# A change to a kernel

A Trainium2 kernel in Tile for eight cores. Each change is traced through the code before it is run; then its result is given, and at the end why.

## The inputs

From the reference program:

~~~python
kernel_name = 'mk_decoder_postln_d1_seqx_r4_0f22d7'
~~~

The reference program's inputs, by name, type and shape, before any split over the cores:

~~~text
x: bfloat16 [4, 512, 512]
ctx_2048: bfloat16 [4, 512, 512]
L0_attn_conv_w: bfloat16 [8192, 1, 4]
L0_attn_w_qkv: bfloat16 [512, 8192]
L0_attn_w_z: bfloat16 [512, 4096]
L0_attn_w_b: bfloat16 [512, 32]
L0_attn_w_a: bfloat16 [512, 32]
L0_attn_w_out: bfloat16 [4096, 512]
L0_attn_dt_bias: bfloat16 [32]
L0_attn_A_log: bfloat16 [32]
L0_attn_norm_w: bfloat16 [128]
L0_xattn_w: bfloat16 [512]
L0_xattn_u: bfloat16 [512]
L0_ffn_A: bfloat16 [64, 16, 512]
L0_ffn_B: bfloat16 [64, 512, 16]
L0_ffn_W: bfloat16 [512, 512]
L0_ffn_bias: bfloat16 [512]
~~~

## The kernel

This version passes the check below. Parts that the changes do not touch are left out, as marked.

~~~python
import numpy as np
import ml_dtypes
import concourse.bass as bass
from concourse import mybir
from concourse.libnrt import (
    PhysicalAddress,
    get_dma_mask_from_physical,
    logical_to_physical_core_id,
)
BF = mybir.dt.bfloat16
F = mybir.dt.float32
ACT = mybir.ActivationFunctionType
OP = mybir.AluOpType
AX = mybir.AxisListType.X
HV, HK = 16, 8
NCH = 4
GCLAMP = -88.0
MASKNEG = -30000.0
PAIRS = ("core_a", "core_b")
def input_shard_spec():
    return {
        "x": (PAIRS, None, None),
# ... lines 23 to 32 left out
def _consts():
    p = np.arange(128)
    ident = np.eye(128, dtype=np.float32)
    l1 = np.zeros((128, 4, 16), np.float32)
    for j in range(4):
        l1[(p // 16) == 2 * j + 1, j, :] = -1.0
    l2 = np.zeros((128, 2, 32), np.float32)
    for j in range(2):
        l2[(p // 32) == 2 * j + 1, j, :] = -1.0
    sel = np.zeros((128, 16), np.float32)
    for q in range(3):
        for h in range(16):
            sel[32 * q + h, h] = 1.0
    maske = np.where(p[None, :] >= p[:, None], 0.0, MASKNEG).astype(np.float32)
    cb = np.concatenate([ident, l1.reshape(128, 64), l2.reshape(128, 64), sel, maske], axis=1)
    cols = np.zeros((128, 8), np.float32)
    cols[:, 0] = 1e-6
    cols[:, 1] = 1e-5
    cols[:, 2] = -0.5
    cols[:, 4:6] = 1.0
    cols[32:48, 4] = -1.0
    cols[:, 3] = 1.0
    eye16 = np.tile(np.eye(16, dtype=np.float32).reshape(1, 256), (128, 1))
    cf = np.concatenate([ident, cols, eye16], axis=1)
    return cb.astype(ml_dtypes.bfloat16), cf
def _bc(ap, shape):
    return ap.to_broadcast(shape)
def kernel(tc, ins, outs):
    nc = tc.nc
    V, S, G, T, SY = nc.vector, nc.scalar, nc.gpsimd, nc.tensor, nc.sync
# ... lines 63 to 67 left out
    scr1 = [nc.dram_tensor(f"scr1{i}", [128, 2, 16, 16], BF) for i in range(2)]
    scrT = [nc.dram_tensor(f"scrT{i}", [128, 2, 16, 16], BF) for i in range(2)]
    scrU = [nc.dram_tensor(f"scrU{i}", [128, 2, 16, 16], BF) for i in range(2)]
    par_sy = SY.partition_id() % 2
    par_v = V.partition_id() % 2
    from contextlib import ExitStack, nullcontext
    es = ExitStack()
    P = es.enter_context(tc.sbuf_pool(name="pers", bufs=1))
    W = es.enter_context(tc.sbuf_pool(name="phW", bufs=3))
    ea = ExitStack()
    A = ea.enter_context(tc.sbuf_pool(name="phA", bufs=1))
    pools = [ea.enter_context(tc.psum_pool(name="psA", bufs=2)), {"mm": 2, "cv": 1, "tr": 2, "lv": 3}]
    def psum(tag, dt=F, shape=(128, 512)):
        return pools[0].tile(list(shape), dt, name=f"ps_{tag}", tag=tag, bufs=pools[1][tag])
    cb = P.tile([128, 128 + 64 + 64 + 16 + 128], BF, name="cb")
    cf = P.tile([128, 128 + 8 + 256], F, name="cf")
    xn = P.tile([128, 4, 512], BF, name="xn")
    xT = P.tile([128, 4, 512], BF, name="xT")
    cwn = A.tile([32, 512], BF, name="cwn")
    cw = ins["L0_attn_conv_w"]
    xv = x_in[0].rearrange("(t p) d -> p t d", p=128)
    SY.dma_start(out=xn[:, 0:2, :], in_=xv[:, 0:2, :])
    S.dma_start(out=cb[:], in_=cb_d[:, :])
    SY.dma_start(out=xn[:, 2:4, :], in_=xv[:, 2:4, :])
    for t0, n, off in ((0, 8, 0), (8, 8, 2048), (16, 16, 4096)):
        SY.dma_start(
            out=cwn[t0:t0 + n, :],
            in_=cw[bass.ds(par_sy * (n * 128) + off, n * 128), 0, :].rearrange("(t p) j -> t (p j)", p=128),
        )
    wab = A.tile([128, 4, 48], BF, name="wab")
# ... lines 98 to 100 left out
    hcol = A.tile([48, 2], BF, name="hcol")
    V.memset(hcol[:], 0.0)
    S.dma_start(out=hcol[0:16, 0:1], in_=ins["L0_attn_dt_bias"].rearrange("(p o) -> p o", o=1))
    S.dma_start(out=hcol[0:16, 1:2], in_=ins["L0_attn_A_log"].rearrange("(p o) -> p o", o=1))
    S.dma_start(out=cf[:], in_=cf_d[:, :])
    ident = cb[:, 0:128]
    m1 = cb[:, 128:192].rearrange("p (b c) -> p b c", b=4)
    m2 = cb[:, 192:256].rearrange("p (b c) -> p b c", b=2)
    sel3 = cb[:, 256:272]
    identf = cf[:, 0:128]
    maskb = cb[:, 272:400]
    eye16 = cf[:, 136:392].rearrange("p (a b) -> p a b", a=16)
    wview = wqkv.rearrange("(k p) n -> p k n", p=128)
    zview = ins["L0_attn_w_z"].rearrange("(k p) n -> p k n", p=128)
    oview = ins["L0_attn_w_out"].rearrange("(h p) n -> p h n", p=128)
    def load_w(view, off):
        w = W.tile([128, 4, 512], BF, name="wch", tag="wch")
        SY.dma_start(out=w[:], in_=view[:, :, bass.ds(off, 512)] if not isinstance(off, int) else view[:, :, off:off + 512])
        return w
    wk = [load_w(wview, par_sy * 1024 + 2048)]
    wk.append(load_w(wview, par_sy * 1024 + (2048 + 512)))
    wq = [load_w(wview, par_sy * 1024 + g * 512) for g in range(2)]
    Kn = P.tile([128, 8, 4, 128], BF, name="Kn")
    Qdec = P.tile([128, 16, 4, 128], BF, name="Qdec")
    AT = P.tile([128, 16, 4, 128], BF, name="AT")
    U = P.tile([128, 16, 4, 128], BF, name="U")
    dgV = P.tile([128, 16, 4, 128], BF, name="dgV")
    preV = P.tile([128, 4, 4, 131], BF, name="preV")
    vs = [P.tile([128, 16, 128], BF, name="vs0"), None]
    zsb = [P.tile([128, 16, 128], BF, name="zs0"), None]
    G.memset(preV[:, :, :, 0:3], 0.0)
    M = P.tile([128, 16, 4, 128], BF, name="MW")
    E = A.tile([128, 16, 4, 128], BF, name="E")
    WT = M
    eGc = P.tile([128, 16, 4], F, name="eGc")
    nEG = P.tile([128, 4, 16], F, name="nEG")
    pEG = P.tile([128, 4, 16], F, name="pEG")
    KTc = P.tile([128, 4, 16], F, name="KTc")
    Vn = None
    epsq = P.tile([128, 4, 8], F, name="epsq")
    mh = P.tile([128, 16], F, name="mh")
    V.memset(mh[:], -0.5)
    def rsqrt_pool(dst, src, shape):
        mv_ = _bc(mh[:, 0:1], shape) if len(shape) == 2 else _bc(mh[:, 0:1].unsqueeze(2), shape)
        G.tensor_tensor(out=dst, in0=src, in1=mv_, op=OP.pow)
    R2 = ea.enter_context(tc.sbuf_pool(name="phR", bufs=2))
    KT = A.tile([128, 8, 4, 128], BF, name="KT")
    Tm = A.tile([128, 16, 4, 128], BF, name="Tm")
    colH = A.tile([128, 3, 4, 16], F, name="colH")
    wcv = A.tile([128, 4, 32], BF, name="wcv")
    pre = [A.tile([128, 515], BF, name=f"pre{i}") for i in range(3)]
# ... lines 152 to 154 left out
    for j in range(4):
        T.transpose(ps[:, j * 32:(j + 1) * 32], cwn[:, j::4], ident[0:32, 0:32])
    V.tensor_copy(wcv[:].rearrange("p j t -> p (j t)"), ps[:, 0:128])
    dgK = [R2.tile([128, 4, 128], BF, name="dgk", tag="dg", bufs=7) for _ in range(8)]
    def build_diag(eng, d, tile_idx):
        eng.tensor_tensor(out=d, in0=_bc(ident.unsqueeze(1), [128, 4, 128]),
                          in1=_bc(wcv[:, :, tile_idx:tile_idx + 1], [128, 4, 128]), op=OP.mult)
    for kh in range(8):
        build_diag(V if kh % 2 else G, dgK[kh][:], 8 + kh)
    for k in range(4):
        ps = psum("tr", BF)
        for t in range(4):
            T.transpose(ps[:, t * 128:(t + 1) * 128], xn[:, t, k * 128:(k + 1) * 128], ident)
        (S.copy if k % 2 else V.tensor_copy)(xT[:, k, :], ps[:])
    eg = ExitStack()
    GP = eg.enter_context(tc.sbuf_pool(name="phG", bufs=1))
    hc = GP.tile([48, 4], F, name="hc")
    V.tensor_copy(hc[:, 0:2], hcol[:])
    S.activation(out=hc[0:16, 2:3], in_=hc[0:16, 1:2], func=ACT.Exp)
    V.tensor_scalar(out=hc[0:16, 3:4], in0=hc[0:16, 2:3], scalar1=-1.0, scalar2=None, op0=OP.mult)
    rmask = GP.tile([16, 512], F, name="rmask")
    V.memset(rmask[:], 1.0)
    V.memset(rmask[:, ::128], 0.0)
    G3 = GP.tile([80, 512], BF, name="G3")
    G.memset(G3[:], 0.0)
    ps = psum("mm")
    for k in range(4):
        T.matmul(ps[0:48, :], wab[:, k, :], xT[:, k, :], start=(k == 0), stop=(k == 3))
    sp = GP.tile([48, 512], F, name="sp")
    S.activation(out=sp[:], in_=ps[0:48, :], func=ACT.Softplus, scale=cf[0:48, 132:133], bias=hc[:, 0:1])
    gt = GP.tile([16, 512], F, name="gt")
    V.tensor_scalar(out=gt[:], in0=sp[0:16, :], scalar1=hc[0:16, 3:4], scalar2=GCLAMP, op0=OP.mult, op1=OP.max)
    Gr = GP.tile([16, 512], F, name="Gr")
    V.tensor_tensor_scan(out=Gr[:], data0=rmask[:], data1=gt[:], initial=0.0, op0=OP.mult, op1=OP.add)
    r1 = GP.tile([16, 512], F, name="r1")
    r2 = GP.tile([16, 512], F, name="r2")
    mid = GP.tile([16, 512], BF, name="mid")
    Gc = GP.tile([16, 4, 128], F, name="Gc")
# ... lines 193 to 195 left out
    V.tensor_tensor(out=r1[:], in0=Gr[:], in1=G3[0:16, :], op=OP.subtract)
    V.tensor_copy(mid[:], r1[:])
    V.tensor_copy(G3[32:48, :], mid[:])
    V.tensor_tensor(out=r2[:], in0=r1[:], in1=mid[:], op=OP.subtract)
# ... lines 200 to 206 left out
    V.scalar_tensor_tensor(out=colH[:, 0, :, :].rearrange("p c h -> p (c h)"), in0=psb[:, 0:64], scalar=-1.0,
                           in1=colH[:, 1, :, :].rearrange("p c h -> p (c h)"), op0=OP.mult, op1=OP.subtract)
    npre = [0]
    def after(ins):
        return tc.issue_after(ins.ins) if ins is not None else nullcontext()
    def proj_conv(w, j, d, dst, behind=None):
        ps = psum("mm")
        for k in range(4):
            T.matmul(ps[:], w[:, k, j * 128:(j + 1) * 128], xT[:, k, :], start=(k == 0), stop=(k == 3))
        pr = pre[npre[0] % 3]
        (S.copy if npre[0] % 2 else V.tensor_copy)(pr[:, 3:515], ps[:])
        npre[0] += 1
        pc = psum("cv")
        for c in range(4):
            for q in range(4):
                T.matmul(pc[:, c * 128:(c + 1) * 128], pr[:, c * 128 + q:c * 128 + q + 128], d[:, q, :],
                         start=(q == 0), stop=(q == 3))
        with after(behind):
            return S.activation(out=dst, in_=pc[:].rearrange("p (c t) -> p c t", c=4), func=ACT.Silu)
    def sumsq(dst, src, init):
        for c in range(4):
            jk = R2.tile([128, 128], BF, name="jk", tag="jk", bufs=2)
            V.tensor_tensor_reduce(out=jk[:], in0=src[:, c, :], in1=src[:, c, :], scale=1.0, scalar=init,
                                   op0=OP.mult, op1=OP.add, accum_out=dst[:, c:c + 1])
    ssk = A.tile([128, 8, 4], F, name="ssk")
    rsk = A.tile([128, 8, 4], F, name="rsk")
    ssq = A.tile([128, 8, 4], F, name="ssqq")
    for kh in range(8):
        last_silu = proj_conv(wk[kh // 4], kh % 4, dgK[kh], Kn[:, kh, :, :])
        sumsq(ssk[:, kh, :], Kn[:, kh, :, :], 1e-6)
        rsqrt_pool(rsk[:, kh, :], ssk[:, kh, :], [128, 4])
        V.tensor_tensor(out=Kn[:, kh, :, :], in0=Kn[:, kh, :, :],
                        in1=_bc(rsk[:, kh, :].unsqueeze(2), [128, 4, 128]), op=OP.mult)
    G.memset(U[:], 0.0)
    G.memset(Tm[:], 0.0)
    last_exp = None
    with after(last_silu):
        S.activation(out=nEG[:], in_=colH[:, 1, :, :], func=ACT.Exp)
    V.tensor_copy(pEG[:], nEG[:])
    V.tensor_scalar(out=nEG[:], in0=nEG[:], scalar1=-1.0, scalar2=None, op0=OP.mult)
    g3c = GP.tile([80, 16, 4], BF, name="g3c")
    V.tensor_tensor(out=g3c[:], in0=_bc(sel3[0:80, :].unsqueeze(2), [80, 16, 4]),
                    in1=_bc(G3[:, 127::128].unsqueeze(1), [80, 16, 4]), op=OP.mult)
    on80 = GP.tile([80, 128], BF, name="on80")
    V.memset(on80[:], 1.0)
    ps = psum("tr")
    T.matmul(ps[:, 0:64], on80[:], g3c[:].rearrange("p h c -> p (h c)"), start=True, stop=True)
    with after(last_silu):
        S.activation(out=eGc[:].rearrange("p h c -> p (h c)"), in_=ps[:, 0:64], func=ACT.Exp)
    L = None
    for kh in range(8):
        for h in (2 * kh, 2 * kh + 1):
            ps = psum("lv")
            T.matmul(ps[:], _bc(sel3[0:80, h:h + 1], [80, 128]), G3[:], start=True, stop=False)
# ... lines 261 to 273 left out
        V.tensor_tensor(out=M[:, sl, :, :].rearrange("p h c t -> p h (c t)"),
                        in0=_bc(pk[:].unsqueeze(1), [128, 2, 512]),
                        in1=E[:, sl, :, :].rearrange("p h c t -> p h (c t)"), op=OP.mult)
# ... lines 277 to 283 left out
    V.tensor_tensor(out=Gcm[:], in0=_bc(G4[:, :, 127:128], [16, 4, 128]), in1=G4, op=OP.subtract)
# ... lines 285 to 287 left out
    V.tensor_tensor(out=colH[:, 2, :, :].rearrange("p c h -> p (c h)"), in0=colH[:, 0, :, :].rearrange("p c h -> p (c h)"),
                    in1=colH[:, 1, :, :].rearrange("p c h -> p (c h)"), op=OP.add)
    V.tensor_tensor(out=colH[:, 2, :, :].rearrange("p c h -> p (c h)"), in0=ps[:, 0:64],
                    in1=colH[:, 2, :, :].rearrange("p c h -> p (c h)"), op=OP.add)
# ... lines 292 to 294 left out
    L = ea.enter_context(tc.sbuf_pool(name="phL", bufs=1, reuse_waits="tile"))
    for hf in range(2):
        Mb = L.tile([128, 2, 16, 16], BF, name="Mb", tag="Mb", bufs=2)
        SY.dma_start(out=Mb[:], in_=scr1[hf][:])
        T32 = L.tile([128, 2, 16, 16], F, name="T32", tag="T32", bufs=1)
        tmp = L.tile([128, 2, 16, 16], F, name="tmp", tag="tmp", bufs=1)
        G.tensor_copy(T32[:], _bc(eye16.unsqueeze(1), [128, 2, 16, 16]))
        for j in range(15):
            n, m = 15 - j, j + 1
            tv = tmp[:, :, 0:n, 0:m]
            V.tensor_tensor(out=tv, in0=_bc(Mb[:, :, j, j + 1:16].unsqueeze(3), [128, 2, n, m]),
                            in1=_bc(T32[:, :, j, 0:m].unsqueeze(2), [128, 2, n, m]), op=OP.mult)
            V.tensor_tensor(out=T32[:, :, j + 1:16, 0:m], in0=T32[:, :, j + 1:16, 0:m], in1=tv, op=OP.subtract)
        Tb = L.tile([128, 2, 16, 16], BF, name="Tb", tag="Tb", bufs=2)
        Ub = L.tile([128, 2, 16, 16], BF, name="Ub", tag="Ub", bufs=2)
        V.tensor_copy(Tb[:], T32[:])
        V.tensor_copy(Ub[:], T32[:].rearrange("p c i j -> p c j i"))
        SY.dma_start(out=scrT[hf][:], in_=Tb[:])
        SY.dma_start(out=scrU[hf][:], in_=Ub[:])
        for dram, full in ((scrT, Tm), (scrU, U)):
            dv = dram[hf][:].rearrange("(k h a) c s t -> k s (h a c) t", k=8, h=8)
            for k in range(8):
                b = slice(16 * k, 16 * k + 16)
                SY.dma_start(out=full[b, 8 * hf:8 * hf + 8, :, b].rearrange("p h c t -> p (h c) t"), in_=dv[k])
    for kh in range(8):
        Qn = R2.tile([128, 4, 128], BF, name="Qn", tag="Qn", bufs=2)
        dq = R2.tile([128, 4, 128], BF, name="dgq", tag="dg", bufs=7)
        build_diag(G, dq[:], kh)
        proj_conv(wq[kh // 4], kh % 4, dq, Qn[:], last_exp)
        sumsq(ssq[:, kh, :], Qn[:], 0.0)
        QT = R2.tile([128, 4, 128], BF, name="QT", tag="QT", bufs=2)
        ps = psum("tr", BF)
        for c in range(4):
            T.transpose(ps[:, c * 128:(c + 1) * 128], Qn[:, c, :], ident)
        S.copy(QT[:], ps[:].rearrange("p (c t) -> p c t", c=4))
        pq = psum("lv")
        for c in range(4):
            T.matmul(pq[:, c * 128:(c + 1) * 128], KT[:, kh, c, :], QT[:, c, :], start=True, stop=True)
        sl = slice(2 * kh, 2 * kh + 2)
        V.tensor_tensor(out=AT[:, sl, :, :].rearrange("p h c t -> p h (c t)"),
                        in0=_bc(pq[:].unsqueeze(1), [128, 2, 512]),
                        in1=E[:, sl, :, :].rearrange("p h c t -> p h (c t)"), op=OP.mult)
        for h in (2 * kh, 2 * kh + 1):
            qd = R2.tile([128, 3, 128], BF, name="qd", tag="qd", bufs=2)
            (V if h % 2 else G).tensor_tensor(out=qd[:], in0=Qn[:, 1:4, :], in1=_bc(pEG[:, 1:4, h:h + 1], [128, 3, 128]), op=OP.mult)
            ps = psum("tr", BF)
            for c in range(3):
                T.transpose(ps[:, c * 128:(c + 1) * 128], qd[:, c, :], ident)
            S.copy(Qdec[:, h, 1:4, :], ps[:, 0:384].rearrange("p (c t) -> p c t", c=3))
    V.tensor_scalar(out=epsq[:], in0=ssq[:].rearrange("p k c -> p c k"), scalar1=1.28e-4, scalar2=1.28e-10, op0=OP.mult, op1=OP.add)
    Zb = [[L.tile([128, 8, 128], BF, name=f"z{l}{i}") for i in range(2)] for l in range(3)]
    for l in range(3):
        for zt in Zb[l]:
            G.memset(zt[:], 0.0)
    for g in range(8):
        sl = slice(2 * g, 2 * g + 2)
        Kd = R2.tile([128, 2, 3, 128], BF, name="Kd", tag="Kd", bufs=2)
        G.tensor_tensor(out=Kd[:], in0=_bc(Kn[:, g:g + 1, 1:4, :], [128, 2, 3, 128]),
                        in1=_bc(nEG[:, 1:4, sl].rearrange("p c h -> p h c").unsqueeze(3), [128, 2, 3, 128]), op=OP.mult)
        Mg = M[:, sl, :, :].rearrange("p h c t -> p (h c) t")
        Tg = Tm[:, sl, :, :].rearrange("p h c t -> p (h c) t")
        Ug = U[:, sl, :, :].rearrange("p h c t -> p (h c) t")
        for l, b in ((0, 16), (1, 32), (2, 64)):
            nb = 64 // b
            Z = Zb[l][g % 2]
            first = lambda ap: ap.rearrange("p u (n two b) -> p u n two b", n=nb, two=2)[:, :, :, 0, :]
            second = lambda ap: ap.rearrange("p u (n two b) -> p u n two b", n=nb, two=2)[:, :, :, 1, :]
            out4 = lambda ps_: ps_[:].rearrange("p (u n b) -> p u n b", u=8, n=nb)
            pz = psum("lv")
            for u in range(8):
                T.matmul(pz[:, u * 64:(u + 1) * 64].rearrange("p (n b) -> p n b", n=nb), Mg[:, u, :],
                         first(Tg)[:, u], start=True, stop=True)
            if l == 2:
                S.activation(out=Z[64:128, :, 0:64], in_=pz[64:128, :].rearrange("p (u b) -> p u b", u=8),
# ... lines 369 to 379 left out
            if l == 0:
                V.tensor_tensor(out=first(Tg), in0=out4(pt), in1=first(Tg), op=OP.add)
                V.tensor_tensor(out=second(Ug), in0=out4(pu), in1=second(Ug), op=OP.add)
            elif l == 1:
                for n in range(2):
                    o = 64 * n
                    S.copy(Tg[o + 32:o + 64, :, o:o + 32], out4(pt)[o + 32:o + 64, :, n, :])
                    S.copy(Ug[o:o + 32, :, o + 32:o + 64], out4(pu)[o:o + 32, :, n, :])
            else:
                S.copy(Ug[0:64, :, 64:128], out4(pu)[0:64, :, 0, :])
        for r in range(2):
            h = 2 * g + r
            pw = psum("tr")
            for c in range(1, 4):
                T.matmul(pw[:, (c - 1) * 128:c * 128], Kd[:, r, c - 1, :], U[:, h, c, :], start=True, stop=True)
            S.copy(WT[:, h, 1:4, :], pw[:, 0:384].rearrange("p (c t) -> p c t", c=3))
    for h in range(16):
        build_diag(G, dgV[:, h, :, :], 16 + h)
    def v_chunk(c, behind=None):
        vt = vs[c % 2]
        for g in range(4):
            w = load_w(wview, par_sy * 2048 + (4096 + g * 512))
            ps = psum("mm")
            for j in range(4):
                for k in range(4):
                    T.matmul(ps[:, j * 128:(j + 1) * 128], w[:, k, j * 128:(j + 1) * 128],
                             xT[:, k, c * 128:(c + 1) * 128], start=(k == 0), stop=(k == 3))
            pv = preV[:, g, :, :]
            if c:
                V.tensor_copy(pv[:, :, 0:3], pv[:, :, 128:131])
            (S.copy if g % 2 else V.tensor_copy)(pv[:, :, 3:131], ps[:].rearrange("p (j t) -> p j t", j=4))
            pc = psum("cv")
            for j in range(4):
                for q in range(4):
                    T.matmul(pc[:, j * 128:(j + 1) * 128], pv[:, j, q:q + 128], dgV[:, 4 * g + j, q, :],
                             start=(q == 0), stop=(q == 3))
            with after(behind):
                S.activation(out=vt[:, 4 * g:4 * g + 4, :], in_=pc[:].rearrange("p (j t) -> p j t", j=4), func=ACT.Silu)
        return vt
    def z_chunk(c):
        zs = zsb[c % 2]
        for g in range(4):
            w = load_w(zview, g * 512)
            ps = psum("mm")
            for k in range(4):
                T.matmul(ps[:], xT[:, k, c * 128:(c + 1) * 128], w[:, k, :], start=(k == 0), stop=(k == 3))
            S.activation(out=zs[:, g * 4:(g + 1) * 4, :], in_=ps[:].rearrange("p (h d) -> p h d", h=4), func=ACT.Silu)
        return zs
# ... lines 428 to 431 left out
    with ExitStack() as eb:
        pools[:] = [eb.enter_context(tc.psum_pool(name="psB", bufs=2)), {"mm": 2, "cv": 1, "ac": 2, "tr": 1, "lv": 2}]
        B1 = eb.enter_context(tc.sbuf_pool(name="phB", bufs=1, reuse_waits="tile"))
        B2 = eb.enter_context(tc.sbuf_pool(name="phB2", bufs=2, reuse_waits="tile"))
        nw = B1.tile([128, 1], BF, name="nw")
        SY.dma_start(out=nw[:], in_=ins["L0_attn_norm_w"].rearrange("(p o) -> p o", o=1))
        nwf = B1.tile([128, 1], F, name="nwf")
        V.tensor_copy(nwf[:], nw[:])
        uwn = B1.tile([128, 2, 2], BF, name="uwn")
        SY.dma_start(out=uwn[:, 0, :], in_=ins["L0_xattn_w"].rearrange("(i p) -> p i", p=128))
        SY.dma_start(out=uwn[:, 1, :], in_=ins["L0_xattn_u"].rearrange("(i p) -> p i", p=128))
        uw = B1.tile([128, 2, 2], F, name="uw")
        V.tensor_copy(uw[:], uwn[:])
        cx = B2.tile([128, 4, 256], BF, name="cx", tag="stage")
        SY.dma_start(out=cx[:], in_=ins["ctx_2048"][0].rearrange("(t p) d -> p t d", p=128))
        vT = B1.tile([128, 2, 512], BF, name="vT")
        bias = B1.tile([1, 512], BF, name="bias")
        SY.dma_start(out=bias[:], in_=ins["L0_ffn_bias"].rearrange("(o j) -> o j", o=1))
        ones = B1.tile([1, 128], BF, name="ones")
        V.memset(ones[:], 1.0)
        aT = B1.tile([128, 4, 1024], BF, name="aT")
        Bt = B1.tile([128, 8, 512], BF, name="Bt")
        wT = B1.tile([128, 4, 512], BF, name="wT")
        def vT_prep():
            for i in range(2):
                ps = psum("tr", BF)
                for t in range(4):
                    T.transpose(ps[:, t * 128:(t + 1) * 128], cx[:, t, i * 128:(i + 1) * 128], ident)
                V.tensor_copy(vT[:, i, :], ps[:])
        def ffn_prep():
            aview = ins["L0_ffn_A"].rearrange("a r h -> (a r) h").rearrange("(k p) h -> p k h", p=128)
            bview = ins["L0_ffn_B"].rearrange("a (q p) r -> q p a r", p=128)
            for half in range(2):
                An = B2.tile([128, 4, 512], BF, name="An", tag="stage")
# ... lines 466 to 471 left out
            for half in range(2):
                Bn = B2.tile([128, 2, 64, 16], BF, name="Bn", tag="stage")
                for q in range(2):
                    SY.dma_start(out=Bn[:, q, :, :], in_=bview[half * 2 + q])
                for q in range(2):
                    for kg in range(2):
                        ps = psum("tr", BF)
                        for k in range(4):
                            T.transpose(ps[:, k * 128:(k + 1) * 128],
                                        Bn[:, q, (kg * 4 + k) * 8:(kg * 4 + k + 1) * 8, :].rearrange("p a r -> p (a r)"), ident)
                        o = (half * 2 + q) * 128
                        (S.copy if kg else V.tensor_copy)(Bt[:, kg * 4:kg * 4 + 4, o:o + 128], ps[:].rearrange("p (k t) -> p k t", k=4))
            Wn = B2.tile([128, 4, 512], BF, name="Wn", tag="stage")
            SY.dma_start(out=Wn[:], in_=ins["L0_ffn_W"].rearrange("(k p) h -> p k h", p=128))
            for k in range(4):
                ps = psum("tr", BF)
                for q in range(4):
                    T.transpose(ps[:, q * 128:(q + 1) * 128], Wn[:, q, k * 128:(k + 1) * 128], ident)
                (S.copy if k % 2 else V.tensor_copy)(wT[:, k, :], ps[:])
        recv = [B1.tile([128, 512], BF, name=f"recv{c}") for c in range(4)]
        part = [B2.tile([128, 512], BF, name=f"part{c}", tag="part", bufs=1) for c in range(4)]
        sx = [B1.tile([128, 2, 2, 256], F, name=f"sx{g}") for g in range(2)]
        sown = [B1.tile([128, 2, 256], F, name=f"sown{g}") for g in range(2)]
        fin = [nc.dram_tensor(f"fin{g}", [8, 128, 512], BF) for g in range(2)]
        fo = [B1.tile([128, 512], BF, name=f"fo{g}") for g in range(2)]
        stq = [None]
        St1 = U[:, :, 0, :]
        onT = Qdec[:, :, 0, :]
        vs[1] = B1.tile([128, 16, 128], BF, name="vs1")
        zsb[1] = B1.tile([128, 16, 128], BF, name="zs1")
        opq = {}
        def scan_buf(nm, c, init):
            if c == 0:
                opq[nm] = B1.tile([128, 2, 129], F, name=nm)
                V.memset(opq[nm][:, :, 0:1], init)
            else:
                V.tensor_copy(opq[nm][:, :, 0:1], opq[nm][:, :, 128:129])
            return opq[nm]
        cc = eb.enter_context(tc.collective(
            replica_groups=[list(range(8))],
            shared_outs=[t[:] for t in (*recv, *sx, *fin)], sems=8))
        def peer_send(dst, src, sem, slot=None, self_too=False):
            n = None
            for arm in tc.SwitchCoreId([mybir.EngineType.Pool], n=512):
                lg = arm.logical
                targets = [lg ^ 1] + ([lg] if self_too else [])
                masks = []
                for t in targets:
                    pd = logical_to_physical_core_id(t, arm.node_id_4, trn_type="TRN2")
                    pa = PhysicalAddress.from_phys(pd)
                    mask = get_dma_mask_from_physical(arm.pa.phys, pd)
                    d = dst if slot is None else slot(dst, lg % 2)
                    cc.remote_dma(d, src, remote_sem=sem, pid=pa.pnc, routing_id=pa.rid, dma_engine_mask=mask)
                    masks.append(bin(mask).count("1"))
                assert n in (None, sum(masks)), (n, masks)
                n = sum(masks)
            return n
        def layernorm_stats(src):
            st = B2.tile([128, 6], F, name="bst")
            V.bn_stats(st[:], src)
            mv = B2.tile([128, 2], F, name="mv")
            V.bn_aggr(mv[:], st[:])
            rstd = B2.tile([128, 1], F, name="rstd")
            V.tensor_scalar(out=rstd[:], in0=mv[:, 1:2], scalar1=1e-5, scalar2=None, op0=OP.add)
            rsqrt_pool(rstd[:], rstd[:], [128, 1])
            return mv, rstd
        def delta_chunk(c, zs, vt):
            ssq = B2.tile([128, 16], F, name="ssq")
            rr = B2.tile([128, 16], F, name="rr")
            So = stq[0]
            if c < 3:
                Sn = M[:, :, 0, :] if c % 2 else St1
                stq[0] = Sn
            for q in range(4):
                hs = slice(4 * q, 4 * q + 4)
                ks = slice(2 * q, 2 * q + 2)
                if c < 3:
                    Kt = B2.tile([128, 4, 128], BF, name="Kt")
                    G.tensor_tensor(out=Kt[:].rearrange("p (k r) t -> p k r t", r=2),
                                    in0=_bc(Kn[:, ks, c, :].unsqueeze(2), [128, 2, 2, 128]),
                                    in1=_bc(KTc[:, c, hs].rearrange("p (k r) -> p k r", r=2).unsqueeze(3), [128, 2, 2, 128]),
                                    op=OP.mult)
                    if c > 0:
                        Sd = B2.tile([128, 4, 128], BF, name="Sd")
                        G.tensor_tensor(out=Sd[:], in0=So[:, hs, :],
                                        in1=_bc(eGc[:, hs, c].unsqueeze(2), [128, 4, 128]), op=OP.mult)
                pd = psum("lv")
                for i in range(4):
                    h = 4 * q + i
                    T.matmul(pd[:, i * 128:(i + 1) * 128], U[:, h, c, :], vt[:, h, :], start=True, stop=(c == 0))
                    if c > 0:
                        T.matmul(pd[:, i * 128:(i + 1) * 128], WT[:, h, c, :], So[:, h, :], start=False, stop=True)
                D = vt[:, hs, :]
                S.copy(D, pd[:].rearrange("p (h d) -> p h d", h=4))
                if c < 3:
                    pst = psum("lv")
                    if c > 0:
                        T.matmul(pst[:], ident, Sd[:].rearrange("p h d -> p (h d)"), start=True, stop=False)
                    for i in range(4):
                        T.matmul(pst[:, i * 128:(i + 1) * 128], Kt[:, i, :], D[:, i, :], start=(c == 0), stop=(c == 0 or i == 3))
                    S.copy(Sn[:, hs, :], pst[:].rearrange("p (h d) -> p h d", h=4))
                po = psum("ac")
                for i in range(4):
                    h = 4 * q + i
                    o = po[:, i * 128:(i + 1) * 128]
                    if c > 0:
                        T.matmul(o, Qdec[:, h, c, :], So[:, h, :], start=True, stop=False)
                    T.matmul(o, AT[:, h, c, :], D[:, i, :], start=(c == 0), stop=True)
                og = zs[:, hs, :]
                V.tensor_tensor(out=og, in0=po[:].rearrange("p (h d) -> p h d", h=4), in1=og, op=OP.mult)
                for i in range(4):
                    h = 4 * q + i
                    jk = B2.tile([128, 128], BF, name=f"jk{q % 2}", tag=f"jk{q % 2}")
                    if q % 2:
                        V.tensor_tensor_reduce(out=jk[:], in0=og[:, i, :], in1=og[:, i, :], scale=1.0, scalar=0.0,
                                               op0=OP.mult, op1=OP.add, accum_out=ssq[:, h:h + 1])
                    else:
                        S.activation(out=jk[:], in_=og[:, i, :], func=ACT.Square, accum_out=ssq[:, h:h + 1])
                V.scalar_tensor_tensor(out=ssq[:, hs].rearrange("p (k r) -> p k r", r=2),
                                       in0=ssq[:, hs].rearrange("p (k r) -> p k r", r=2), scalar=1.0 / 128,
                                       in1=_bc(epsq[:, c, ks].unsqueeze(2), [128, 2, 2]), op0=OP.mult, op1=OP.add)
                rsqrt_pool(rr[:, hs], ssq[:, hs], [128, 4])
                G.tensor_tensor(out=og, in0=og, in1=_bc(rr[:, hs].unsqueeze(2), [128, 4, 128]), op=OP.mult)
                pt = psum("tr", BF)
                for i in range(4):
                    T.transpose(pt[:, i * 128:(i + 1) * 128], og[:, i, :], ident)
                S.activation(out=onT[:, hs, :], in_=pt[:].rearrange("p (h d) -> p h d", h=4), func=ACT.Copy, scale=nwf[:])
            pw = psum("ac")
            for q in range(4):
                wo = load_w(oview[:, 4 * q:4 * q + 4, :], 0)
                for i in range(4):
                    h = 4 * q + i
                    T.matmul(pw[:], onT[:, h, :], wo[:, i, :], start=(h == 0), stop=(h == 15))
            S.copy(part[c][:], pw[:])
            n = peer_send(recv[c][:], part[c][:], cc.sems[c])
            x0 = B2.tile([128, 512], F, name="x0")
            V.tensor_tensor(out=x0[:], in0=pw[:], in1=xn[:, c, :], op=OP.add)
            cc.wait_inc(cc.sems[c], n, acquire=[recv[c][:]])
            return x0
        def wkv_chunk(c, x0):
            x1 = x0
            V.tensor_tensor(out=x1[:], in0=x0[:], in1=recv[c][:], op=OP.add)
            mv, rstd = layernorm_stats(x1[:])
            k1 = B2.tile([128, 256], F, name="k1", bufs=1)
# ... lines 616 to 620 left out
            kT = B2.tile([128, 2, 128], F, name="kT", bufs=1)
# ... lines 622 to 629 left out
            xx = B2.tile([128, 4, 2, 128], F, name="xx", tag="stage")
            no = B2.tile([128, 2, 128], F, name="no", bufs=1)
# ... lines 632 to 640 left out
            ev = B2.tile([128, 2, 128], F, name="ev", bufs=1)
            V.tensor_tensor(out=ev[:], in0=ex[:, 1, :, :], in1=vv, op=OP.mult)
            for i in range(2):
                V.tensor_tensor_scan(out=Pb[:, i, t0 + 1:t0 + 129], data0=ex[:, 0, i, :], data1=ev[:, i, :],
                                     initial=Pb[:, i, t0:t0 + 1], op0=OP.mult, op1=OP.add)
                V.tensor_tensor_scan(out=Qb[:, i, t0 + 1:t0 + 129], data0=ex[:, 0, i, :], data1=ex[:, 1, i, :],
                                     initial=Qb[:, i, t0:t0 + 1], op0=OP.mult, op1=OP.add)
            pp_ = Pb[:, :, t0:t0 + 128]
            qp_ = Qb[:, :, t0:t0 + 128]
            nu = B2.tile([128, 2, 128], F, name="nu", tag="no", bufs=1)
            de = B2.tile([128, 2, 128], F, name="de", bufs=1)
            e2 = B2.tile([128, 2, 128], F, name="e2", tag="k1", bufs=1)
            G.tensor_tensor(out=e2[:], in0=ex[:, 3, :, :], in1=vv, op=OP.mult)
            V.tensor_tensor(out=de[:], in0=ex[:, 2, :, :], in1=qp_, op=OP.mult)
            V.tensor_tensor(out=de[:], in0=de[:], in1=ex[:, 3, :, :], op=OP.add)
            V.reciprocal(de[:], de[:])
            V.tensor_tensor(out=nu[:], in0=ex[:, 2, :, :], in1=pp_, op=OP.mult)
            V.tensor_tensor(out=nu[:], in0=nu[:], in1=e2[:], op=OP.add)
            V.tensor_tensor(out=nu[:], in0=nu[:], in1=de[:], op=OP.mult)
            V.tensor_tensor(out=sown[c // 2][:, :, (c % 2) * 128:(c % 2) * 128 + 128], in0=nu[:], in1=kT[:], op=OP.add)
        def ffn(g):
            n = peer_send(sx[g][:], sown[g][:], cc.sems[4 + g], slot=lambda d, r: d[:, r, :, :], self_too=True)
            cc.wait_inc(cc.sems[4 + g], n, acquire=[sx[g][:]])
            se = B2.tile([128, 4, 128], F, name="se", tag="stage")
            V.tensor_copy(se[:], sx[g][:].rearrange("p a i t -> p (a i) t")[:, :, bass.ds(par_v * 128, 128)])
            ps = psum("tr")
            for k in range(4):
                T.transpose(ps[:, k * 128:(k + 1) * 128], se[:, k, :], identf)
            mv, rstd = layernorm_stats(ps[:])
            x2 = B2.tile([128, 512], F, name="x2", bufs=1)
            V.tensor_scalar(out=x2[:], in0=ps[:], scalar1=mv[:, 0:1], scalar2=rstd[:], op0=OP.subtract, op1=OP.mult)
            xh = B2.tile([128, 2, 512], BF, name="xh", bufs=1)
            S.copy(xh[:, 0, :], x2[:])
            V.tensor_tensor(out=xh[:, 1, :], in0=x2[:], in1=xh[:, 0, :], op=OP.subtract)
            x2T = B2.tile([128, 2, 4, 128], BF, name="x2T", bufs=1)
            for i in range(2):
                pt = psum("tr", BF)
                for k in range(4):
                    T.transpose(pt[:, k * 128:(k + 1) * 128], xh[:, i, k * 128:(k + 1) * 128], ident)
                (V.tensor_copy if i else S.copy)(x2T[:, i, :, :], pt[:].rearrange("p (k t) -> p k t", k=4))
            pv = [psum("lv"), psum("lv")]
            vsq = B2.tile([128, 64, 16], F, name="vsq", tag="stage")
# ... lines 683 to 692 left out
            arr = B2.tile([128, 64], F, name="arr", bufs=1)
            V.tensor_reduce(out=arr[:], in_=vsq[:], axis=AX, op=OP.add)
            top = B2.tile([128, 8], F, name="top", bufs=1)
            V.max(top[:], arr[:])
            ro = B2.tile([128, 64], F, name="ro", bufs=1)
# ... lines 698 to 703 left out
            vr = B2.tile([128, 16], F, name="vr", bufs=1)
            V.tensor_reduce(out=vr[:], in_=rv[:].rearrange("p a r -> p r a"), axis=AX, op=OP.add)
            ov = B2.tile([128, 64, 16], BF, name="ov", tag="xh", bufs=1)
            V.tensor_tensor(out=ov[:], in0=_bc(ro[:].unsqueeze(2), [128, 64, 16]), in1=_bc(vr[:].unsqueeze(1), [128, 64, 16]), op=OP.mult)
            ovT = B2.tile([128, 8, 128], BF, name="ovT", tag="x2T", bufs=1)
# ... lines 709 to 716 left out
            x3 = B2.tile([128, 512], F, name="x3", tag="x0")
# ... lines 718 to 720 left out
            n = cc.remote_dma_broadcast_einops(fin[g][:], fo[g][:], remote_sem=cc.sems[6 + g], repeat="R p f -> S R p f")
            cc.wait_inc(cc.sems[6 + g], n, acquire=[fin[g][:]])
            for r in range(2):
                ov_ = outs[0].rearrange("b (g r p) d -> g r p b d", g=2, r=2)[g, r]
# ... lines 725 to 742 left out
~~~

## The check

Each version is built for the chip and then run in the instruction-level simulator with its race detector on. The run must end, and the outputs must be finite and agree with the reference within bounds. A version can fail by a data race, a semaphore race, a deadlock, NaN or inf, wrong values, a read of memory that it has not written, or a refusal by the build. The simulator fills memory that was never written with NaN and refuses most reads of bytes that still belong to an earlier tile. Tile gives a tile its slot at its first write; tiles of one tag take their slots in the order in which the code first writes them, while other ready work may be reordered; a deadlock over slots is found when the kernel is built.

## Change 1, to the kernel above

~~~diff
--- before.py
+++ after.py
@@ -44,7 +44,8 @@
         for h in range(16):
             sel[32 * q + h, h] = 1.0
     maske = np.where(p[None, :] >= p[:, None], 0.0, MASKNEG).astype(np.float32)
-    cb = np.concatenate([ident, l1.reshape(128, 64), l2.reshape(128, 64), sel, maske], axis=1)
+    eye16 = np.tile(np.eye(16, dtype=np.float32).reshape(1, 256), (128, 1))
+    cb = np.concatenate([ident, l1.reshape(128, 64), l2.reshape(128, 64), sel, maske, eye16], axis=1)
     cols = np.zeros((128, 8), np.float32)
     cols[:, 0] = 1e-6
     cols[:, 1] = 1e-5
@@ -52,8 +53,7 @@
     cols[:, 4:6] = 1.0
     cols[32:48, 4] = -1.0
     cols[:, 3] = 1.0
-    eye16 = np.tile(np.eye(16, dtype=np.float32).reshape(1, 256), (128, 1))
-    cf = np.concatenate([ident, cols, eye16], axis=1)
+    cf = np.concatenate([ident, cols], axis=1)
     return cb.astype(ml_dtypes.bfloat16), cf
 def _bc(ap, shape):
     return ap.to_broadcast(shape)
@@ -79,8 +79,8 @@
     pools = [ea.enter_context(tc.psum_pool(name="psA", bufs=2)), {"mm": 2, "cv": 1, "tr": 2, "lv": 3}]
     def psum(tag, dt=F, shape=(128, 512)):
         return pools[0].tile(list(shape), dt, name=f"ps_{tag}", tag=tag, bufs=pools[1][tag])
-    cb = P.tile([128, 128 + 64 + 64 + 16 + 128], BF, name="cb")
-    cf = P.tile([128, 128 + 8 + 256], F, name="cf")
+    cb = P.tile([128, 128 + 64 + 64 + 16 + 128 + 256], BF, name="cb")
+    cf = P.tile([128, 128 + 8], F, name="cf")
     xn = P.tile([128, 4, 512], BF, name="xn")
     xT = P.tile([128, 4, 512], BF, name="xT")
     cwn = A.tile([32, 512], BF, name="cwn")
@@ -109,7 +109,7 @@
     sel3 = cb[:, 256:272]
     identf = cf[:, 0:128]
     maskb = cb[:, 272:400]
-    eye16 = cf[:, 136:392].rearrange("p (a b) -> p a b", a=16)
+    eye16 = cb[:, 400:656].rearrange("p (a b) -> p a b", a=16)
     wview = wqkv.rearrange("(k p) n -> p k n", p=128)
     zview = ins["L0_attn_w_z"].rearrange("(k p) n -> p k n", p=128)
     oview = ins["L0_attn_w_out"].rearrange("(h p) n -> p h n", p=128)
@@ -128,7 +128,7 @@
     preV = P.tile([128, 4, 4, 131], BF, name="preV")
     vs = [P.tile([128, 16, 128], BF, name="vs0"), None]
     zsb = [P.tile([128, 16, 128], BF, name="zs0"), None]
-    G.memset(preV[:, :, :, 0:3], 0.0)
+    V.memset(preV[:, :, :, 0:3], 0.0)
     M = P.tile([128, 16, 4, 128], BF, name="MW")
     E = A.tile([128, 16, 4, 128], BF, name="E")
     WT = M
@@ -142,7 +142,7 @@
     V.memset(mh[:], -0.5)
     def rsqrt_pool(dst, src, shape):
         mv_ = _bc(mh[:, 0:1], shape) if len(shape) == 2 else _bc(mh[:, 0:1].unsqueeze(2), shape)
-        G.tensor_tensor(out=dst, in0=src, in1=mv_, op=OP.pow)
+        return G.tensor_tensor(out=dst, in0=src, in1=mv_, op=OP.pow)
     R2 = ea.enter_context(tc.sbuf_pool(name="phR", bufs=2))
     KT = A.tile([128, 8, 4, 128], BF, name="KT")
     Tm = A.tile([128, 16, 4, 128], BF, name="Tm")
@@ -155,6 +155,7 @@
     for j in range(4):
         T.transpose(ps[:, j * 32:(j + 1) * 32], cwn[:, j::4], ident[0:32, 0:32])
     V.tensor_copy(wcv[:].rearrange("p j t -> p (j t)"), ps[:, 0:128])
+    G.memset(U[:], 0.0)
     dgK = [R2.tile([128, 4, 128], BF, name="dgk", tag="dg", bufs=7) for _ in range(8)]
     def build_diag(eng, d, tile_idx):
         eng.tensor_tensor(out=d, in0=_bc(ident.unsqueeze(1), [128, 4, 128]),
@@ -176,7 +177,7 @@
     V.memset(rmask[:], 1.0)
     V.memset(rmask[:, ::128], 0.0)
     G3 = GP.tile([80, 512], BF, name="G3")
-    G.memset(G3[:], 0.0)
+    V.memset(G3[:], 0.0)
     ps = psum("mm")
     for k in range(4):
         T.matmul(ps[0:48, :], wab[:, k, :], xT[:, k, :], start=(k == 0), stop=(k == 3))
@@ -234,12 +235,12 @@
     for kh in range(8):
         last_silu = proj_conv(wk[kh // 4], kh % 4, dgK[kh], Kn[:, kh, :, :])
         sumsq(ssk[:, kh, :], Kn[:, kh, :, :], 1e-6)
-        rsqrt_pool(rsk[:, kh, :], ssk[:, kh, :], [128, 4])
+        last_pow = rsqrt_pool(rsk[:, kh, :], ssk[:, kh, :], [128, 4])
         V.tensor_tensor(out=Kn[:, kh, :, :], in0=Kn[:, kh, :, :],
                         in1=_bc(rsk[:, kh, :].unsqueeze(2), [128, 4, 128]), op=OP.mult)
-    G.memset(U[:], 0.0)
-    G.memset(Tm[:], 0.0)
     last_exp = None
+    with after(last_pow):
+        G.memset(Tm[:], 0.0)
     with after(last_silu):
         S.activation(out=nEG[:], in_=colH[:, 1, :, :], func=ACT.Exp)
     V.tensor_copy(pEG[:], nEG[:])
@@ -316,10 +317,12 @@
             for k in range(8):
                 b = slice(16 * k, 16 * k + 16)
                 SY.dma_start(out=full[b, 8 * hf:8 * hf + 8, :, b].rearrange("p h c t -> p (h c) t"), in_=dv[k])
+    last_qd = None
     for kh in range(8):
         Qn = R2.tile([128, 4, 128], BF, name="Qn", tag="Qn", bufs=2)
         dq = R2.tile([128, 4, 128], BF, name="dgq", tag="dg", bufs=7)
-        build_diag(G, dq[:], kh)
+        with after(last_pow):
+            build_diag(G, dq[:], kh)
         proj_conv(wq[kh // 4], kh % 4, dq, Qn[:], last_exp)
         sumsq(ssq[:, kh, :], Qn[:], 0.0)
         QT = R2.tile([128, 4, 128], BF, name="QT", tag="QT", bufs=2)
@@ -336,7 +339,8 @@
                         in1=E[:, sl, :, :].rearrange("p h c t -> p h (c t)"), op=OP.mult)
         for h in (2 * kh, 2 * kh + 1):
             qd = R2.tile([128, 3, 128], BF, name="qd", tag="qd", bufs=2)
-            (V if h % 2 else G).tensor_tensor(out=qd[:], in0=Qn[:, 1:4, :], in1=_bc(pEG[:, 1:4, h:h + 1], [128, 3, 128]), op=OP.mult)
+            qi = (V if h % 2 else G).tensor_tensor(out=qd[:], in0=Qn[:, 1:4, :], in1=_bc(pEG[:, 1:4, h:h + 1], [128, 3, 128]), op=OP.mult)
+            last_qd = last_qd if h % 2 else qi
             ps = psum("tr", BF)
             for c in range(3):
                 T.transpose(ps[:, c * 128:(c + 1) * 128], qd[:, c, :], ident)
@@ -349,7 +353,8 @@
     for g in range(8):
         sl = slice(2 * g, 2 * g + 2)
         Kd = R2.tile([128, 2, 3, 128], BF, name="Kd", tag="Kd", bufs=2)
-        G.tensor_tensor(out=Kd[:], in0=_bc(Kn[:, g:g + 1, 1:4, :], [128, 2, 3, 128]),
+        with after(last_qd):
+          G.tensor_tensor(out=Kd[:], in0=_bc(Kn[:, g:g + 1, 1:4, :], [128, 2, 3, 128]),
                         in1=_bc(nEG[:, 1:4, sl].rearrange("p c h -> p h c").unsqueeze(3), [128, 2, 3, 128]), op=OP.mult)
         Mg = M[:, sl, :, :].rearrange("p h c t -> p (h c) t")
         Tg = Tm[:, sl, :, :].rearrange("p h c t -> p (h c) t")
@@ -394,7 +399,8 @@
                 T.matmul(pw[:, (c - 1) * 128:c * 128], Kd[:, r, c - 1, :], U[:, h, c, :], start=True, stop=True)
             S.copy(WT[:, h, 1:4, :], pw[:, 0:384].rearrange("p (c t) -> p c t", c=3))
     for h in range(16):
-        build_diag(G, dgV[:, h, :, :], 16 + h)
+        with after(last_qd):
+            build_diag(G, dgV[:, h, :, :], 16 + h)
     def v_chunk(c, behind=None):
         vt = vs[c % 2]
         for g in range(4):
@@ -490,8 +496,8 @@
                 (S.copy if k % 2 else V.tensor_copy)(wT[:, k, :], ps[:])
         recv = [B1.tile([128, 512], BF, name=f"recv{c}") for c in range(4)]
         part = [B2.tile([128, 512], BF, name=f"part{c}", tag="part", bufs=1) for c in range(4)]
-        sx = [B1.tile([128, 2, 2, 256], F, name=f"sx{g}") for g in range(2)]
-        sown = [B1.tile([128, 2, 256], F, name=f"sown{g}") for g in range(2)]
+        sx = [B1.tile([128, 2, 2, 128], F, name=f"sx{g}") for g in range(2)]
+        sown = [B1.tile([128, 2, 2, 128], F, name=f"sown{g}") for g in range(2)]
         fin = [nc.dram_tensor(f"fin{g}", [8, 128, 512], BF) for g in range(2)]
         fo = [B1.tile([128, 512], BF, name=f"fo{g}") for g in range(2)]
         stq = [None]
@@ -510,18 +516,18 @@
         cc = eb.enter_context(tc.collective(
             replica_groups=[list(range(8))],
             shared_outs=[t[:] for t in (*recv, *sx, *fin)], sems=8))
-        def peer_send(dst, src, sem, slot=None, self_too=False):
+        def peer_send(dst, src, sem, halves=False):
             n = None
             for arm in tc.SwitchCoreId([mybir.EngineType.Pool], n=512):
                 lg = arm.logical
-                targets = [lg ^ 1] + ([lg] if self_too else [])
+                targets = [lg ^ 1] + ([lg] if halves else [])
                 masks = []
                 for t in targets:
                     pd = logical_to_physical_core_id(t, arm.node_id_4, trn_type="TRN2")
                     pa = PhysicalAddress.from_phys(pd)
                     mask = get_dma_mask_from_physical(arm.pa.phys, pd)
-                    d = dst if slot is None else slot(dst, lg % 2)
-                    cc.remote_dma(d, src, remote_sem=sem, pid=pa.pnc, routing_id=pa.rid, dma_engine_mask=mask)
+                    d = dst[:, lg % 2, :, :] if halves else dst
+                    cc.remote_dma(d, src[:, t % 2, :, :] if halves else src, remote_sem=sem, pid=pa.pnc, routing_id=pa.rid, dma_engine_mask=mask)
                     masks.append(bin(mask).count("1"))
                 assert n in (None, sum(masks)), (n, masks)
                 n = sum(masks)
@@ -598,7 +604,8 @@
                 S.activation(out=onT[:, hs, :], in_=pt[:].rearrange("p (h d) -> p h d", h=4), func=ACT.Copy, scale=nwf[:])
             pw = psum("ac")
             for q in range(4):
-                wo = load_w(oview[:, 4 * q:4 * q + 4, :], 0)
+                wo = B2.tile([128, 4, 512], BF, name="wo", tag="wo")
+                SY.dma_start(out=wo[:], in_=oview[:, 4 * q:4 * q + 4, :])
                 for i in range(4):
                     h = 4 * q + i
                     T.matmul(pw[:], onT[:, h, :], wo[:, i, :], start=(h == 0), stop=(h == 15))
@@ -657,12 +664,11 @@
             V.tensor_tensor(out=nu[:], in0=ex[:, 2, :, :], in1=pp_, op=OP.mult)
             V.tensor_tensor(out=nu[:], in0=nu[:], in1=e2[:], op=OP.add)
             V.tensor_tensor(out=nu[:], in0=nu[:], in1=de[:], op=OP.mult)
-            V.tensor_tensor(out=sown[c // 2][:, :, (c % 2) * 128:(c % 2) * 128 + 128], in0=nu[:], in1=kT[:], op=OP.add)
+            V.tensor_tensor(out=sown[c // 2][:, c % 2, :, :], in0=nu[:], in1=kT[:], op=OP.add)
         def ffn(g):
-            n = peer_send(sx[g][:], sown[g][:], cc.sems[4 + g], slot=lambda d, r: d[:, r, :, :], self_too=True)
+            n = peer_send(sx[g][:], sown[g][:], cc.sems[4 + g], halves=True)
             cc.wait_inc(cc.sems[4 + g], n, acquire=[sx[g][:]])
-            se = B2.tile([128, 4, 128], F, name="se", tag="stage")
-            V.tensor_copy(se[:], sx[g][:].rearrange("p a i t -> p (a i) t")[:, :, bass.ds(par_v * 128, 128)])
+            se = sx[g][:].rearrange("p a i t -> p (a i) t")
             ps = psum("tr")
             for k in range(4):
                 T.transpose(ps[:, k * 128:(k + 1) * 128], se[:, k, :], identf)
~~~

### Trace

1. The hunks in order.
 - `_consts`: eye16 moves from `cf` (F) to `cb` (BF).
 - `cb` grows to 656 columns, `cf` shrinks to 136; `eye16` becomes `cb[:, 400:656]`.
 - The memset of `preV[..., 0:3]` goes from G to V.
 - `rsqrt_pool` returns its instruction.
 - `G.memset(U)` moves up, before the `dgK` builds.
 - The memset of `G3` goes from G to V.
 - `last_pow` is kept; `G.memset(Tm)` goes behind it.
 - The G `build_diag` for `dq` goes behind `last_pow`.
 - `last_qd` records the even-h G multiply.
 - The `Kd` multiply and the `dgV` builds go behind `last_qd`.
 - `sx`, `sown` become [128,2,2,128] F.
 - `peer_send` takes `halves`, slicing source by target and destination by sender.
 - `wo` leaves pool W for B2, tag "wo", 2 slots.
 - wkv's last write goes to `sown[c//2][:, c%2]`.
 - ffn drops the `se` copy and reads `sx` directly.

2. Constants. Widths: 128+64+64+16+128 = 400, plus 256 = 656, matching the `cb` tile. `cf`: 128+8 = 136, matching. `cols` stays at 128..135, so `cf[0:48, 132:133]` is still column 4. `S.dma_start(out=cb[:], in_=cb_d[:, :])` needs `cb_d` of 656 columns; its declaration lies in lines 63 to 67 or in the spec, left out. `input_shard_spec` starts before `_consts`, and whether the declaration takes its shape from the arrays is not printed. The old text shows no width elsewhere, and the diff changes none, so a derived shape is the natural reading, though unseen.

3. Reader of `eye16`: `G.tensor_copy(T32[:], _bc(eye16.unsqueeze(1), [128, 2, 16, 16]))`. Source is now BF, output F; 0 and 1 are exact in bf16. GPSIMD converts in an fp32 path and both operands are in SBUF. The values in T32 are the same.

4. preV and G3 memsets on V. preV zero columns are read by `pv[:, j, q:q+128]` for chunk 0; Tile tracks the write before it. The V memset of `G3` covers 80 partitions, followed by partition writes such as `G3[32:48, :]` on V. Write after write on one engine is ordered by Tile's tracking. Rows 16..31 and 48..63 stay zero either way.

5. U memset earlier. `U` is a P tile with bufs 1 and its own name, so its slot has no former holder. The next writers afterward are the `scrU` DMAs, readers come later. Does anything between write U? Between the new and old places the printed code touches dgK, xT, G3, Kn, and not U. The memset is still first.

6. `with after(last_pow): G.memset(Tm[:], 0.0)`. `after` uses `ins.ins`. `last_silu` is the return of `S.activation` and has `.ins`; `G.tensor_tensor` returns the same kind of object, presumably as any engine builder does. The edge is added from each instruction traced on that engine, Pool; the pow is on Pool. Does any cycle arise? pow for kh=7 depends on ssk, Kn 7, dgK 7, xT, wk. None of these waits on Tm. Tm is an A tile with one slot and its first write is this memset. No cycle.

7. `dq` behind `last_pow`: tag "dg", 7 slots, 8 dgk plus 8 dgq. dgk 0..7 are first written in order; dgk 7 needs the slot of dgk 0, freed after proj_conv 0. dgq kh=0 takes the slot of dgk 1, freed by its matmuls. last_pow (kh=7) needs dgk 7 only, written earlier. dgq 7 takes the slot 7 positions earlier, dgq 0, freed by proj_conv of Q head 0. All of it runs forward.

8. `last_qd`: inside the loop, h=2kh is even so `qi` is on G and is stored; h=2kh+1 leaves it. After kh=7 it is the G multiply of h=14. `Kd` behind it: Kd's matmul consumers come later, and qd of h=14 needs Qn 7, pEG, and qd slots freed by transposes. No qd needs Kd. `Kd` has 2 slots, first written in loop order. The indentation of the `with` body (two extra spaces) is legal, as the continuation is inside parentheses. `dgV` likewise: each is Pool behind a Pool instruction earlier in program order.

9. Collective shapes. Formerly `sx` [128, 2, 2, 256] F, `d[:, r]` = [128,2,256] and the source [128,2,256]. Now `sown[g]` is [p, half, i, t]. Writer: c=0 writes `sown[0][:, 0, :, :]`, c=1 `[:, 1]`, c=2 `sown[1][:, 0]`, c=3 `sown[1][:, 1]`; each [128,2,128], equal to `nu`. Send: core lg to target t: `src[:, t % 2]` into `dst[:, lg % 2]`, [128,2,128] to [128,2,128]. So target t gets from both ranks half t%2, at slot of sender. Formerly every target got both halves and read `bass.ds(par_v * 128, 128)`, par_v = partition_id % 2. Is logical id parity the same as partition_id parity? The previous slot `lg % 2` laid senders out by logical id, and par_v selects each core's features by partition id; feature order in a (i) needed the two to agree for k=(a i) to be in model order. So they agree, and t%2 equals the receiver's par_v.

10. Old se: index (a i), t within half par_v. New se: sx rearranged to (a i) by 128, the same values. a stride is 2*128 and i stride 128, so the merge is contiguous. For the even core: half 0 from senders 0 and 1, in slots 0 and 1.

11. Does the semaphore count change? n sums mask bits over two targets, unchanged by size. Each send lasts as before: peer and self. `cc.wait_inc(cc.sems[4 + g], n, acquire=[sx[g][:]])` follows; each sem is used for one g, once. The peer's write before this core has allocated sx: `shared_outs` lists sx, and sx[g] is B1, one name each, written by remote only. Both slots are filled, each half by one sender, so no byte is left unwritten.

12. Source reads: the DMA reads sown within the SwitchCoreId arm; Tile tracks it. Each arm takes different slices, but the write of both halves comes earlier in program order (wkv chunks c=2g, 2g+1). Are the dependencies tracked when each arm reads only one half? lg=0: targets 1 and 0 read halves 1 and 0, so each arm reads both. The wait covers both.

13. Reading `sx` by the PE: `T.transpose(ps[...], se[:, k, :], identf)`, F in, F psum, [128,128] SBUF; the former se was F too. Does the transpose wait on the acquire? Formerly V read sx under the same acquire, which is recorded as a write of sx in tracking; the PE read is a dependent of that in the same way. sx is not reused: one name, bufs 1. Nothing else writes it.

14. `se` left tag "stage" (2 slots): the order is now cx, the first xx, An, An, Bn, Bn, Wn, then the other xx's and vsq's. A removal shortens the ring. ffn's `vsq` now takes the slot after the xx before it; xx's readers finish in wkv_chunk before. Lines there are partly left out, but the readers precede vsq in code order.

15. `wo` tag: B2 bufs 2, [128,4,512] BF = 4 KiB per partition, so 8 KiB. Refunds: sx each 4 KiB to 2 KiB, saving 4 KiB; sown same size (2 KiB). P: cb +512, cf −1024. Stage is still max 4 KiB by An and vsq. Net about +3.5 KiB in phase B. The total cannot be formed in full: lines omitted include the Pb, Qb tiles. Visible P: Kn 8K, Qdec, AT, U, dgV, M 16K each = 80K, xn, xT 8K, preV about 4K, vs0, zs0 8K, W 12K: roughly 122K. B1: aT 8K, Bt 8K, wT 4K, vT 2K, recv 4K, sx 4K, sown 4K, fo 2K, vs1, zs1 8K, others several: about 48K plus scan buffers. B2: stage 8K, part 4K, wo 8K, Kt 2K, Sd 2K, x0 4K, k1, kT, no, ev, de 5K, x2 2K, xh 2K, x2T 2K, jk 1K: about 40K. Sum about 210K before the omitted tiles, against about 208 KiB.

16. Correct step 15 by bytes. P: cb 1312, cf 544, xn 4096, xT 4096, Kn 8192, five of 16384 = 81920, preV 4192, vs0 4096, zs0 4096, eGc to KTc 1024, epsq 128, mh 64: 113760. W: 3×4096 = 12288. B1: nw/uw small 64, vT 2048, bias 1024, ones 256, aT 8192, Bt 8192, wT 4096, recv 4096, sx 4096, sown 4096, fo 2048, vs1 and zs1 8192: 46400; the scan buffers Pb and Qb at 1032: 2064. B2: stage 8192, part 4096, wo 8192, Kt 2048, Sd 2048, jk0/jk1 1024, x0 4096, k1 1024, kT 1024, no 1024, ev 1024, de 1024, x2 2048, xh 2048, x2T 2048, small about 1.4K: 42.4K bytes. Total about 217900 bytes, 212.8 KiB, while usable is 224−16 = 208 KiB by the Trainium skill's account. But the passing version would sum near 209 KiB by the same count with tiles still omitted, so the carveout cannot bind at 16 KiB in this build; the limit in use is unseen. Against 224 KiB there are about 11 KiB for omitted tiles. The total stays unformed.

17. wo ordering: SY loads earlier rotated with the z/v loads in tag wch; now they hold their own slots, each freed by four matmuls. Two slots, four loads per chunk, in code order; no cycle.

18. Weighing. Ordering, counts and data layout all close. The riskiest new access is the direct read of `sx` by the PE, closed by `cc.wait_inc(..., acquire=[sx[g][:]])`. The residual risk is space, from about 3.5 KiB of growth with an unseen total. Forecast: it passes.

Verdict before the run: it passes the check (chance of passing: 80 in 100).

### Result

The version was refused by the build.

~~~text
ValueError: Not enough space for pool "phB2" with 38.03125 kb per partition, max_allocated=0 in MemoryType.SB. There was 36.28125 kb per partition left
Pool allocated at kernel.py:495
~~~

## Trying a fix

The message gives `phB2` a need of 38.03125 KiB per partition against 36.28125 left, so 1.75 KiB is missing. The printed tags, each padded to 32 bytes, give that need exactly: `wo` takes two slots of 4 KiB, the rest 30.03125. Step 16 counted `part` as 4 KiB, but its four names share one tag with `bufs=1`, hence 1 KiB. The new `wo` tile adds 8 KiB, while `sx` refunds 4 KiB and `cb` with `cf` 0.5 KiB. The net growth is 3.5 KiB; the old slack was 1.75. A repair must free 1.75 KiB. Giving `wo` one slot frees 4 KiB and keeps its loads out of tag `wch`. Returning it to `load_w` would undo the move, and sharing `stage` would tie it to `cx` and the ffn tiles.

~~~diff
--- before.py
+++ after.py
@@ -605,5 +605,5 @@
             pw = psum("ac")
             for q in range(4):
-                wo = B2.tile([128, 4, 512], BF, name="wo", tag="wo")
+                wo = B2.tile([128, 4, 512], BF, name="wo", tag="wo", bufs=1)
                 SY.dma_start(out=wo[:], in_=oview[:, 4 * q:4 * q + 4, :])
                 for i in range(4):
~~~

`phB2` falls to 34.03125 KiB, leaving 2.25 KiB of the 36.28125. With one slot each `wo` load waits for the four matmuls of the load before it; those need only `onT` and that earlier load, so no cycle over the slot arises. What remains is a fault that the refusal hid, in the split `sown` sends, the direct read of `sx` or the new order edges on Pool. The trace closed those, so a pass is likely. Chance of passing: 87 in 100.

The patched version passed the check.

The run confirms that one `wo` slot brings `phB2` within its space and that nothing hidden fails; the patched version was not run on a chip. It cures the fault but gives up the second `wo` buffer, so a load cannot overlap the matmuls reading the previous one. The forecast's "need only `onT` and that earlier load" is false: the matmuls also need `pw`, a slot of tag "ac". Narrower `wo` tiles could also save space, untested.

## Why change 1 failed

The rule comes from the message: a pool must fit in the space per partition that the other pools leave, counted as slot bytes times `bufs` for each tag. Before the change the loads went through `load_w` into the ring of pool `W`, which keeps its size, and 1.75 KiB of slack protected these lines. Dropping `se` frees nothing, because tag "stage" remains, and `sown` keeps its size.

On a chip. The build refuses this version, so no program exists and nothing reaches a chip.

The trace in hindsight. Step 16 failed. It counted "part 4096", although four tiles share one 1024-byte slot. The printed B2 tiles sum to 37888 + 1056 = 38944 bytes, exactly the size in the message, so the lines left out add nothing to B2.

The step's addition was off as well: its own terms come to about 216900 bytes, not 217900, and its "small about 1.4K" should be 1056. In B1 it left out padding: `nw`, `nwf`, `uwn` and `uw` take four slots of 32 bytes, 128 and not 64, and each scan buffer takes 1056 bytes and not 1032. That makes 112 bytes too few, which does not alter the comparison below. From its inflated sum the step put the earlier kernel near 209 KiB and concluded "the carveout cannot bind at 16 KiB", discarding the Trainium skill's figure of about 208 KiB usable. With B2 corrected to 38944, the step's own other sums give 113760 + 12288 + 46400 + 2064 + 38944 = 213456 bytes. That exceeds the figure of about 208 KiB even before any omitted tile, while 3584 bytes less fits. The contradiction was a sign to recount, not to drop the limit.

Step 15's +3.5 KiB was right; its 4K for `part` was the same slip. Step 18 then rated space a mere residual risk. The patched version passed with one `wo` slot fewer, so the other parts of the change hold under the check.

To carry over. When a change gives a tile a new tag, for example by moving a load out of a shared ring, add slot bytes × bufs against what is really freed, counting tiles of one tag once per slot. If the sum says the passing kernel exceeds the limit, recount before rejecting the limit.
